# Selective scan, top-2 expert mixture, causal attention and gated feed-forward layers

A Trainium2 kernel in Tile, and a series of changes to it. Each change is traced through the code, then its result is given.

The kernel handles four sequences of 512 tokens in two phases, and generators interleave the instructions of the different stages. In the first phase `scan` steps through 16 states per sequence. ScalarE forms the decays, TensorE spreads inputs and accumulates into `yps`, and `close`, `route` and `scatter` send token rows to `sorted_x` for the experts. In the second phase `maxima` finds each query's largest causal score. `exps` recomputes transposed scores with that maximum subtracted, masks them and exponentiates into twelve `p` slots, and `weigh` multiplies the result by the values. Tracked accesses to each tile order the engines, slots are released after the last access, and a few manual dependences and the `manual_schedule` blocks fix further order.

## The inputs

The reference program's inputs, by name, type and shape:

~~~text
L0_attn_a_hidden_states: float32 [4, 512, 128]
L0_attn_a_rms1_w: float32 [128]
L0_attn_a_rms2_w: float32 [128]
L0_attn_a_in_proj_w: float32 [128, 512]
L0_attn_a_conv_w: float32 [256, 1, 4]
L0_attn_a_conv_b: float32 [256]
L0_attn_a_x_proj_w: float32 [256, 96]
L0_attn_a_dt_proj_w: float32 [64, 256]
L0_attn_a_dt_proj_b: float32 [256]
L0_attn_a_A_log: float32 [256, 16]
L0_attn_a_D_skip: float32 [256]
L0_attn_a_out_proj_w: float32 [256, 128]
L0_attn_a_router_w: float32 [128, 8]
L0_attn_a_Wg: float32 [8, 128, 512]
L0_attn_a_Wu: float32 [8, 128, 512]
L0_attn_a_Wd: float32 [8, 512, 128]
L0_attn_b_W_dq: float32 [64, 128]
L0_attn_b_W_uq: float32 [128, 64]
L0_attn_b_W_dkv: float32 [64, 128]
L0_attn_b_W_uk: float32 [128, 64]
L0_attn_b_W_uv: float32 [128, 64]
L0_attn_b_W_o: float32 [128, 128]
L0_ffn_w_gate: int32 [384, 128]
L0_ffn_w_up: int32 [384, 128]
L0_ffn_w_down: int32 [128, 384]
~~~

## The kernel

This version passes the check below. Parts that the changes do not touch are left out, as marked.

~~~python
from contextlib import ExitStack
import concourse.bass as bass
import concourse.tile as tile
from concourse import mybir
from concourse.masks import make_identity
from concourse._compat import with_exitstack
F32 = mybir.dt.float32
I32 = mybir.dt.int32
BF16 = mybir.dt.bfloat16
AF = mybir.ActivationFunctionType
ALU = mybir.AluOpType
AX = mybir.AxisListType
PSUM = bass.MemoryType.PSUM
P = 128
B, L, C = 4, 512, 128
NT = L // P
EI, NS, KW, DTR = 256, 16, 4, 64
NE = EI // P
NEXP, FF = 8, 512
NFC = FF // P
HID = 384
NHC = HID // P
NH, HS, KVL = 16, 8, 64
NG = 4
EPS = 1e-5
WBUFS = 2
PBUFS = 12
GROUPS = [[0], [1], [2, 3]]
BIG = 3.0e38
ENG = mybir.EngineType
ORDERED = {ENG.PE, ENG.DVE, ENG.Activation, ENG.SP}
@with_exitstack
def block_kernel(ctx, tc, x, rms1_w, rms2_w, in_proj_w, conv_w, conv_b, x_proj_w,
# ... lines 34 to 36 left out
    const = ctx.enter_context(tc.tile_pool(name="const", bufs=1))
    keep = ctx.enter_context(tc.tile_pool(name="keep", bufs=B))
    small = ctx.enter_context(tc.tile_pool(name="small", bufs=4))
    xs = [keep.tile([P, NT, C], F32, tag="x", name=f"x{b}") for b in range(B)]
    for b in range(1):
        nc.sync.dma_start(xs[b], x[b].rearrange("(t p) c -> p t c", p=P))
    def load(name, shape, src, eng=None, dt=F32, pool=const):
        t = pool.tile(shape, dt, tag=name, name=name)
        (eng or nc.sync).dma_start(t, src)
        return t
    def column(v, n):
        return v.rearrange("(c p o) -> p c o", p=P, o=1)
# ... lines 49 to 54 left out
    ident = const.tile([P, P], F32, tag="ident", name="ident")
    make_identity(nc, ident)
    cmask = const.tile([P, P], F32, tag="cmask", name="cmask")
    nc.gpsimd.memset(cmask, 0.0)
    nc.gpsimd.affine_select(
        out=cmask, in_=cmask, pattern=[[-1, P]],
        compare_op=ALU.is_ge, fill=-BIG, base=0, channel_multiplier=1,
    )
    cmaskT = const.tile([P, P], F32, tag="cmaskT", name="cmaskT")
    nc.gpsimd.memset(cmaskT, 0.0)
    nc.gpsimd.affine_select(
        out=cmaskT, in_=cmaskT, pattern=[[1, P]],
        compare_op=ALU.is_ge, fill=-BIG, base=0, channel_multiplier=-1,
    )
    rank_i = const.tile([P, NEXP], I32, tag="rank_i", name="rank_i")
    nc.gpsimd.iota(rank_i, pattern=[[-1, NEXP]], base=NEXP, channel_multiplier=0)
    rank = const.tile([P, NEXP], F32, tag="rank", name="rank")
    nc.vector.tensor_copy(rank, rank_i)
    below = const.tile([3, L], BF16, tag="below", name="below")
    nc.gpsimd.memset(below, -1.0)
    identb = const.tile([P, P], BF16, tag="identb", name="identb")
    nc.vector.tensor_copy(identb, ident)
    maskq = const.tile([P, P], BF16, tag="maskq", name="maskq")
    nc.vector.tensor_copy(maskq, cmask)
    maskk = const.tile([P, P], BF16, tag="maskk", name="maskk")
    nc.vector.tensor_copy(maskk, cmaskT)
    ones = const.tile([P, P], BF16, tag="ones", name="ones")
    nc.gpsimd.memset(ones, 1.0)
    before = const.tile([P, P], BF16, tag="before", name="before")
    nc.gpsimd.affine_select(
        out=before, in_=ones, pattern=[[1, P]],
        compare_op=ALU.is_gt, fill=0.0, base=0, channel_multiplier=-1,
    )
    NTILES = [2 * NT * len(g) + NEXP - 1 for g in GROUPS]
    ROWS = [NT * len(g) * P for g in GROUPS]
    MOST = max(NTILES)
    ones32 = const.tile([P, NEXP], F32, tag="ones32", name="ones32")
    nc.gpsimd.memset(ones32, 1.0)
    restart = const.tile([P, NEXP, NT], F32, tag="restart", name="restart")
    nc.gpsimd.memset(restart, 1.0)
    nc.gpsimd.memset(restart[:, :, 0:1], 0.0)
    tile_i = const.tile([P, MOST], I32, tag="tile_i", name="tile_i")
    nc.gpsimd.iota(tile_i, pattern=[[1, MOST]], base=0, channel_multiplier=0)
    tile_f = const.tile([P, MOST], F32, tag="tile_f", name="tile_f")
    nc.vector.tensor_copy(tile_f, tile_i)
    regions = {}
    for r in sorted(set(ROWS)):
        region_i = const.tile([P, NEXP], I32, tag=f"region_i{r}", name="region_i")
        nc.gpsimd.iota(region_i, pattern=[[r, NEXP]], base=0, channel_multiplier=0)
        regions[r] = const.tile([P, NEXP], F32, tag=f"region{r}", name="region")
        nc.vector.tensor_copy(regions[r], region_i)
    fwg = const.tile([P, HID], F32, tag="fwg", name="fwg")
    fwu = const.tile([P, HID], F32, tag="fwu", name="fwu")
    fwd = const.tile([P, NHC, C], F32, tag="fwd", name="fwd")
    def rsqrt(v, n, pool=small, tag="rs", r=None):
        if r is None:
            r = pool.tile([P, n], F32, tag=f"{tag}{n}", name="rs_r")
        t = pool.tile([P, n], F32, tag=f"{tag}t{n}", name="rs_t")
        nc.vector.tensor_scalar(
            t.bitcast(I32), v.bitcast(I32), 1, None, ALU.logical_shift_right
        )
        nc.vector.tensor_scalar(
# ... lines 117 to 123 left out
    def moments(src, mv=None):
        if mv is None:
            mv = small.tile([P, NT, 2], F32, tag="mv", name="mv")
        st = small.tile([P, NT, 6], F32, tag="st", name="st")
        for t in range(NT):
            nc.vector.bn_stats(st[:, t, :], src[:, t, :])
        for t in range(NT):
            nc.vector.bn_aggr(mv[:, t, :], st[:, t, :])
        return mv
    def less(mean, r, n, pool=small, tag="nm", to=None):
        if to is None:
            to = pool.tile([P, n], F32, tag=f"{tag}{n}", name="nm")
        nc.vector.scalar_tensor_tensor(to, mean, -1.0, r, ALU.mult, ALU.mult)
        return to
    def scaled(dst, src, r, nm):
        for t in range(NT):
            nc.scalar.activation(
                dst[:, t, :], src[:, t, :], AF.Identity,
                scale=r[:, t : t + 1], bias=nm[:, t : t + 1],
            )
    def transposed(ps, dst, src, scale=None):
        pt = ps.tile([P, L], F32, tag="mm" if ps is ps_m else "sc", name="pt")
        for t in range(NT):
            nc.tensor.transpose(pt[:, t * P : (t + 1) * P], src[:, t, :], ident)
        if scale is None:
            nc.scalar.copy(dst, pt)
        else:
            nc.scalar.activation(dst, pt, AF.Copy, scale=scale)
    hs = {}
    base = [keep.tile([P, NT, C], F32, tag="base", name=f"base{b}") for b in range(B)]
    gates = [keep.tile([P, NT, 2], F32, tag="gates", name=f"gates{b}") for b in range(B)]
    hits = [keep.tile([P, NT, 2, NEXP], F32, tag="hits", name=f"hits{b}") for b in range(B)]
    rows = [keep.tile([P, NT, 2], I32, tag="rows", name=f"rows{b}") for b in range(B)]
    rows_y = [keep.tile([P, NT, 2], I32, tag="rows_y", name=f"rows_y{b}") for b in range(B)]
    place = {b: (g, i) for g, seqs in enumerate(GROUPS) for i, b in enumerate(seqs)}
    dram0 = ctx.enter_context(tc.tile_pool(name="m_dram", bufs=1, space=bass.MemoryType.DRAM))
    sorted_x = [
        dram0.tile([NEXP * ROWS[g], C], F32, tag=f"xg{g}", name=f"xg{g}") for g in range(len(GROUPS))
    ]
    sorted_y = [
        dram0.tile([NTILES[g] * P, C], F32, tag=f"yg{g}", name=f"yg{g}") for g in range(len(GROUPS))
    ]
    ps = ps_m = ctx.enter_context(tc.tile_pool(name="ps_m", bufs=1, space=PSUM))
    ps_s = ctx.enter_context(tc.tile_pool(name="ps_s", bufs=2, space=PSUM))
    wt = ctx.enter_context(tc.tile_pool(name="tiles", bufs=2))
    def tmp(name, shape, dt=F32, n=P):
        return wt.tile([n] + shape, dt, tag=name, name=name)
    taken = {}
    def number(b):
# ... lines 173 to 176 left out
        pr = ps.tile([P, 2, NT, NEXP], F32, tag="mm", name="prank")
        for i, m in enumerate((before, ones)):
            nc.tensor.matmul(
                pr[:, i].rearrange("p j e -> p (j e)"), m, both.rearrange("p j e -> p (j e)"),
                start=True, stop=True,
# ... lines 182 to 208 left out
        nc.vector.tensor_copy(rows[b], rowf)
    def scatter(b):
        g = place[b][0]
        yield
        for t in range(NT):
            for k in range(2):
                done = nc.gpsimd.indirect_dma_start(
                    sorted_x[g], bass.IndirectOffsetOnAxis(ap=rows[b][:, t, k : k + 1], axis=0),
                    hs[b][:, t, :], None,
                ).ins
                tc.declare_no_dep(done, group=f"rows{g}", reason="no two tokens have the same row")
                tc.add_to_no_dep_group(f"rows{g}", done)
                if k and t < NT - 1:
                    yield
                    yield
# ... lines 224 to 266 left out
    def halved(dst, th, g, other):
        nc.vector.scalar_tensor_tensor(th, th, 1.0, g, ALU.add, ALU.mult)
        nc.vector.scalar_tensor_tensor(dst, th, 0.5, other, ALU.mult, ALU.mult)
    def experts(g):
# ... lines 271 to 280 left out
        for i in range(-1, n + 3):
# ... lines 282 to 284 left out
            if i - 2 in hidden:
                th, pg, pu = hidden.pop(i - 2)
                hT = wt.tile([P, NFC, P], F32, tag="mh", name="mh")
# ... lines 288 to 291 left out
            if i + 1 < n:
# ... lines 293 to 297 left out
                xt[k] = wt.tile([P, C], F32, tag="xt", name="xt", bufs=3)
                nc.sync.dma_start(xt[k], sorted_x[g][bass.ds(at, P), :])
            if 0 <= i < n:
                e = of.pop(i)
                wgu[i] = w = wt.tile([P, 2, FF], F32, tag="wgu", name="wgu", bufs=WBUFS)
                nc.sync.dma_start(w[:, 0, :], Wg[bass.ds(e, 1)].rearrange("o p f -> p (o f)"))
                nc.sync.dma_start(w[:, 1, :], Wu[bass.ds(e, 1)].rearrange("o p f -> p (o f)"))
                wd[i] = wt.tile([P, NFC, C], F32, tag="wd", name="wd", bufs=3)
# ... lines 306 to 308 left out
            if i in xt:
                pt = ps.tile([P, P], F32, tag="mm", name="mpt")
                nc.tensor.transpose(pt, xt.pop(i), ident)
                xT[i] = wt.tile([P, P], F32, tag="xTm", name="xTm")
                nc.scalar.activation(xT[i], pt, AF.Copy, scale=r2w[:, 0, :])
            if i - 1 in xT:
                rows_in, w = xT.pop(i - 1), wgu.pop(i - 1)
                pgu = []
                for k in range(2):
                    pp = ps_s.tile([P, NFC, P], F32, tag="sc", name=("mpg", "mpu")[k])
# ... lines 319 to 324 left out
                th = wt.tile([P, NFC, P], F32, tag="th", name="thm")
                nc.scalar.activation(th, pgu[0], AF.Tanh, scale=0.5)
                hidden[i - 1] = th, *pgu
            if i - 2 in wd:
                w = wd.pop(i - 2)
                pd = ps.tile([P, P], F32, tag="mm", name="mpd")
# ... lines 331 to 334 left out
                ys[i - 2] = wt.tile([P, C], F32, tag="ym", name="ym")
                nc.scalar.copy(ys[i - 2], pd)
            yield
    def combine(b):
        g = place[b][0]
        got = []
        for t in range(NT + 2):
# ... lines 342 to 348 left out
            for k in range(2 if t < NT else 0):
                yk = wt.tile([P, C], F32, tag="yk", name="yk", bufs=6)
# ... lines 351 to 357 left out
    def layernorm(dst, src):
        mv = moments(src)
        yield
        yield
        v = small.tile([P, NT], F32, tag="v", name="ln_v")
        nc.vector.tensor_scalar(v, mv[:, :, 1], EPS, None, ALU.add)
        r = rsqrt(v, NT)
        scaled(dst, src, r, less(mv[:, :, 0], r, NT))
        yield
    def ffn(src, dst):
        xn = wt.tile([P, NT, C], F32, tag="xn", name="xn", bufs=1)
        yield from layernorm(xn, src)
        xT = wt.tile([P, L], F32, tag="xT", name="xT", bufs=1)
        transposed(ps, xT, xn)
        yield
        hT = wt.tile([P, NHC, L], F32, tag="fh", name="fh", bufs=1)
        for f in range(NHC + 1):
# ... lines 375 to 381 left out
            pg = ps_s.tile([P, L], F32, tag="sc", name="pg")
            nc.tensor.matmul(pg, fwg[:, cols], xT, start=True, stop=True)
            pu = ps_s.tile([P, L], F32, tag="sc", name="pu")
            nc.tensor.matmul(pu, fwu[:, cols], xT, start=True, stop=True)
            th = wt.tile([P, L], F32, tag="th", name="th")
            nc.scalar.activation(th, pg, AF.Tanh, scale=0.5)
            yield
        pd = ps.tile([P, NT, C], F32, tag="mm", name="fpd")
# ... lines 390 to 395 left out
        o = wt.tile([P, NT, C], F32, tag="xn", name="fo", bufs=1)
# ... lines 397 to 399 left out
    def first_ffn(b):
        yield from ffn(base[b], xs[b])
    def last(b):
        yield from ffn(base[b], base[b])
        nc.sync.dma_start(out[b].rearrange("(t p) c -> p t c", p=P), base[b])
    class Stream:
        def __init__(self, *gens):
            self.gens, self.half, self.wants = list(gens), 0, None
        def add(self, *gens):
            self.gens += gens
        def begin(self):
            if self.half:
                return
            while self.gens:
                self.wants = next(self.gens[0], self)
                if self.wants is not self:
                    self.half = 1
                    return
                self.gens.pop(0)
        def end(self):
            self.half = 0
            next(self.gens[0], None)
        def rest(self):
            for g in self.gens:
                yield from g
    stores = {}
    def project(b):
        xn = wt.tile([P, NT, C], F32, tag="xn", name="axn", bufs=1)
        yield from layernorm(xn, xs[b])
        xT = wt.tile([P, L], F32, tag="xT", name="axT", bufs=1)
# ... lines 430 to 432 left out
        pq = ps.tile([P, L], F32, tag="mm", name="pq")
        nc.tensor.matmul(pq, w_qk[0], xT, start=True, stop=True)
        qk = wt.tile([P, L], F32, tag="qk", name="qk")
        nc.scalar.copy(qk, pq)
        yield
        q_d = dram0.tile([3, HS, NH, L], BF16, tag="q_d", name="q_d", bufs=2)
        k_d = dram0.tile([3, 3, HS, NH, L], BF16, tag="k_d", name="k_d", bufs=2)
        for half in range(2):
            yield
            rows = slice(half * KVL, (half + 1) * KVL)
            pq = ps.tile([P, L], F32, tag="mm", name="pu")
            nc.tensor.matmul(pq, w_up[rows, :], qk[rows, :], start=True, stop=True)
            full = wt.tile([P, L], F32, tag="full", name="full", bufs=1)
            parts = wt.tile([P, 3, L], BF16, tag="parts", name="parts", bufs=1)
# ... lines 447 to 459 left out
    w_up = const.tile([P, C], F32, tag="w_up", name="w_up")
    veff = const.tile([P, C], F32, tag="veff", name="veff")
    vs = [
        const.tile([P, NT, NH * (HS + 1) + 32], F32, tag=f"va{i}", name=f"va{i}") for i in range(2)
    ]
    def prepare():
        by_head = w_up.rearrange("p (d h) -> p h d", h=NH)
        nc.vector.tensor_copy(by_head[0:KVL], w_uq.rearrange("p (h d) -> p h d", d=HS))
        pk = ps.tile([P, L], F32, tag="mm", name="pk")
        nc.tensor.matmul(pk[:, 0:C], w_uq, w_dq, start=True, stop=True)
        m1 = const.tile([P, C], F32, tag="m1", name="m1")
        nc.scalar.copy(m1, pk[:, 0:C])
        yield
        pk = ps.tile([P, L], F32, tag="mm", name="pk")
# ... lines 474 to 476 left out
        pk = ps.tile([P, L], F32, tag="mm", name="pk")
# ... lines 478 to 482 left out
    def turn(*streams):
        for stream in streams:
            stream.begin()
        halves(streams)
    def halves(streams):
        free = True
        for stream in streams:
            if stream.half and (free or stream.wants != "sc"):
                free = free and stream.wants != "sc"
                stream.end()
    closing, tokens, tiles = Stream(), Stream(), Stream()
    def start(b):
        g, i = place[b]
        if i == len(GROUPS[g]) - 1:
            tiles.add(experts(g), onward(g))
        return
        yield
    def onward(g):
        for b in GROUPS[g]:
            tokens.add(combine(b), first_ffn(b), project(b))
        return
        yield
    with ExitStack() as first:
        w1 = first.enter_context(tc.tile_pool(name="s1", bufs=1))
        w2 = first.enter_context(tc.tile_pool(name="s2", bufs=2))
        w3 = first.enter_context(tc.tile_pool(name="s3", bufs=3))
        dram1 = first.enter_context(tc.tile_pool(name="s_dram", bufs=2, space=bass.MemoryType.DRAM))
        ps_x = first.enter_context(tc.tile_pool(name="ps_x", bufs=1, space=PSUM))
        ps_b = first.enter_context(tc.tile_pool(name="ps_b", bufs=1, space=PSUM))
        ps_y = first.enter_context(tc.tile_pool(name="ps_y", bufs=1, space=PSUM))
        h0, xi, sz, dt, bc, c_d, delta, du = {}, {}, {}, {}, {}, {}, {}, {}
        w_k = w1.tile([P, KW, EI], F32, tag="w_k", name="w_k")
        cwb = w3.tile([P, EI, KW], F32, tag="hc", name="cwb", bufs=3)
        nc.sync.dma_start(cwb, conv_w.rearrange("e o k -> o e k").to_broadcast([P, EI, KW]))
        A = load("A", [P, NE, NS], A_log.rearrange("(c p) n -> p c n", p=P))
# ... lines 518 to 523 left out
        w_qk.append(const.tile([P, 2 * KVL], F32, tag="w_qk", name="w_qk"))
# ... lines 525 to 531 left out
        hT = w1.tile([P, L + KW - 1], F32, tag="hT", name="hT")
        nc.gpsimd.memset(hT[:, 0 : KW - 1], 0.0)
        decays = []
        for i in range(3):
            da = w1.tile([P, NE, L], F32, tag=f"da{i}", name=f"da{i}")
            nc.gpsimd.memset(da[:, 1, 0:1], 0.0)
            decays.append(da)
        mv0 = w1.tile([P, B, NT, 2], F32, tag="mv0", name="mv0")
        norms = {}
        for k in ("r", "m"):
            norms[k] = w1.tile([P, 2, B, NT], F32, tag=k, name=k)
        def deviations(seqs):
            lo, n = seqs[0], len(seqs)
            mean, var = (mv0[:, lo : lo + n, :, k] for k in range(2))
            v = w1.tile([P, 2, n, NT], F32, tag=f"v{n}", name="v0")
            nc.vector.tensor_scalar(v[:, 0], var, EPS, None, ALU.add)
            nc.vector.tensor_scalar(v[:, 1], var, 1.0 + EPS, EPS * EPS, ALU.mult, ALU.add)
            r = w1.tile([P, 2, n, NT], F32, tag=f"vr{n}", name="vr")
            rsqrt(v.rearrange("p k b t -> p (k b t)"), 2 * n * NT, w1, f"ln{n}",
                  r.rearrange("p k b t -> p (k b t)"))
            for k in range(2):
                nc.vector.tensor_copy(norms["r"][:, k, lo : lo + n], r[:, k])
                nc.vector.scalar_tensor_tensor(
                    norms["m"][:, k, lo : lo + n], mean, -1.0, r[:, k], ALU.mult, ALU.mult
                )
        def early():
            for b in range(2, B):
                moments(xs[b], mv0[:, b])
                yield
                yield
            deviations(range(2, B))
            yield
            zero = w1.tile([P, NE * L], F32, tag="y", name="zero")
            nc.gpsimd.memset(zero, 0.0)
            yield
            pieces = []
            for g, xg in enumerate(sorted_x):
                part = 2 * NT * NEXP * P // 4
                pieces += [xg[i * part : (i + 1) * part] for i in range(NEXP * ROWS[g] // part)]
            for k, to in enumerate(pieces):
                if k % 2 == 0:
                    yield
                nc.sync.dma_start(
                    to.rearrange("(p r) c -> p (r c)", p=P),
                    zero.unsqueeze(1).to_broadcast([P, to.shape[0] * C // P // (NE * L), NE * L]),
                )
                if k % 2:
                    yield
            raw = None
            for dst, src in (
                (fwg, w_gateT), (fwu, w_upT), (fwd, w_downT.rearrange("(c p) m -> p c m", p=P)),
                (None, None),
            ):
                if raw is not None:
                    nc.vector.tensor_scalar(raw[0], raw[1], 1.0 / 127.0, None, ALU.mult)
                yield
                if dst is not None:
                    raw = dst, w1.tile(list(dst.shape), I32, tag="y", name="raw")
                    nc.sync.dma_start(raw[1], src)
                yield
        def prepared():
            yield
            yield
            for _ in prepare():
                yield
                yield
        def front(b):
            hn = wt.tile([P, NT, C], F32, tag="xn", name="hn", bufs=1)
# ... lines 600 to 603 left out
            xi[b] = w2.tile([P, NE, L], F32, tag="xi", name=f"xi_{b}")
            sz[b] = w2.tile([P, NE, L], F32, tag="sz", name=f"sz_{b}")
            pms = []
            for e in range(NE):
                pm = ps_s.tile([P, L], F32, tag="sc", name="pm")
# ... lines 609 to 624 left out
            for e in range(NE):
                pm = ps_s.tile([P, L], F32, tag="sc", name="pm")
# ... lines 627 to 631 left out
            h0[b] = w2.tile([P, NT, C], F32, tag="h0", name=f"h0_{b}")
            scaled(h0[b], xs[b], norms["r"][:, 0, b], norms["m"][:, 0, b])
            yield "sc"
            pm = ps_s.tile([P, L], F32, tag="sc", name="pdt")
# ... lines 636 to 640 left out
            dt[b] = w1.tile([DTR, L], F32, tag="dt", name="dt")
# ... lines 642 to 644 left out
            pm = ps_s.tile([P, L], F32, tag="sc", name="pbc")
# ... lines 646 to 650 left out
            bc[b] = w2.tile([96, L], BF16, tag="bc", name=f"bc_{b}")
            rest = w1.tile([96, L], F32, tag="bc_rest", name="bc_rest")
            mid = w1.tile([96, L], BF16, tag="bc_mid", name="bc_mid")
            cr = w1.tile([96, L], F32, tag="bc_c", name="bc_c")
            nc.scalar.copy(bc[b], pm[0:96, :])
            nc.scalar.copy(cr, pm[0:96, :])
            c_d[b] = dram1.tile([NS, L], F32, tag="c_d", name="c_d")
            nc.sync.dma_start(c_d[b], cr[NS : 2 * NS, :])
            yield
            y = w1.tile([P, NE, L], F32, tag="sp_y", name="sp_y")
            d = w1.tile([P, NE, L], F32, tag="sp_d", name="sp_d")
            delta[b] = dl = w2.tile([P, NE, L], F32, tag="delta", name=f"delta_{b}")
            du[b] = r = w2.tile([P, NE, L], F32, tag="du", name=f"du_{b}")
            yield "sc"
            for e in range(NE):
                pd = ps_s.tile([P, L], F32, tag="sc", name="pd")
# ... lines 667 to 693 left out
        def decay(s):
            b, n = divmod(s, NS)
            dec[s] = da = decays[s % 3]
            for e in range(NE):
                nc.scalar.activation(
                    da[:, e, e:], delta[b][:, e, e:], AF.Exp, scale=A[:, e, n : n + 1]
                )
            cs = w3.tile([P, L], F32, tag="cs", name="cs", bufs=3)
            nc.sync.dma_start(cs, c_d[b][n : n + 1, :].to_broadcast([P, L]))
            taps[s] = [cs]
        def spread(s):
            b, n = divmod(s, NS)
            pb = ps_b.tile([P, L], F32, tag="pb", name="pb")
            nc.tensor.matmul(
                pb, pick[:, n : n + 1].to_broadcast([96, P]), bc[b], start=True, stop=True
            )
            taps[s].append(pb)
        def accumulate(s, hc):
            b, n = divmod(s, NS)
            if n == 0:
                yps[b] = ps_y.tile([P, NE, L], F32, tag="yp", name="yp")
            for e in range(NE):
                nc.tensor.matmul(
                    yps[b][:, e, :], ident, hc[:, e, :], start=(n == 0), stop=(n == NS - 1)
                )
# ... lines 719 to 721 left out
        def queued(ins):
            traced = nc.cur_bb.bb.instructions
            if mark:
                at = next(k for k in reversed(range(len(traced))) if traced[k] is mark[0])
                between = [i for i in traced[at + 1 :] if i.engine == ENG.Pool and i is not ins]
                for i in between:
                    tc.add_manual_dep(i, mark[0].name, order, reason="behind the step's product")
                for i in between or mark:
                    tc.add_manual_dep(ins, i.name, order, reason="before the step's product")
            mark[:] = [ins]
        def product(s):
            nc.vector.tensor_tensor(
                bxs[s], du[s // NS], taps[s][1].unsqueeze(1).to_broadcast([P, NE, L]), ALU.mult
            )
        bxs = {}
        def scan(s, streams):
            if s == 0:
# ... lines 739 to 741 left out
                bxs[0] = ps_x.tile([P, NE, L], F32, tag="bx", name="bx")
# ... lines 743 to 747 left out
            hst = w3.tile([P, NE, L], F32, tag="hst", name="hst", bufs=2)
# ... lines 749 to 759 left out
            hc = w3.tile([P, NE, L], F32, tag="hc", name="hc", bufs=3)
            done = nc.gpsimd.tensor_tensor(
                hc, hst, cs.unsqueeze(1).to_broadcast([P, NE, L]), ALU.mult
            ).ins
            queued(done)
            if beside:
                tc.add_manual_dep(done, beside[-1].name, behind, reason="behind the small ones")
            taps.pop(s)
            late.append((s, hc))
            if s + 1 < B * NS:
                bxs[s + 1] = ps_x.tile([P, NE, L], F32, tag="bx", name="bx")
                product(s + 1)
            halves(streams)
        def close(b):
            yield
            yp = yps.pop(b)
            y = w1.tile([P, NE, L], F32, tag="y", name="y")
            for e in range(NE):
                nc.vector.scalar_tensor_tensor(
                    y[:, e, :], xi[b][:, e, :], Dk[:, e, :], yp[:, e, :], ALU.mult, ALU.add
                )
            nc.gpsimd.tensor_tensor(y, y, sz[b], ALU.mult)
            yield
            yield
            po = ps.tile([P, NT, C], F32, tag="mm", name="po")
            for t in range(NT):
                for e in range(NE):
                    nc.tensor.matmul(
                        po[:, t, :], y[:, e, t * P : (t + 1) * P], w_op[:, e, :],
                        start=(e == 0), stop=(e == NE - 1),
                    )
            yield
            h2 = wt.tile([P, NT, C], F32, tag="h2", name="h2", bufs=1)
            nc.vector.tensor_tensor(h2, po, h0[b], ALU.add)
            hs[b] = wt.tile([P, NT, C], F32, tag="hs", name=f"hs{b}")
            ss = small.tile([P, NT], F32, tag="ss", name="ss")
            for t in range(NT):
                nc.scalar.activation(
                    hs[b][:, t, :], h2[:, t, :], AF.Square, accum_out=ss[:, t : t + 1]
                )
            yield
            nc.gpsimd.tensor_tensor(base[b], xs[b], h2, ALU.add)
            yield
            v = small.tile([P, NT], F32, tag="v", name="rms_v")
            nc.vector.tensor_scalar(v, ss, 1.0 / C, EPS, ALU.mult, ALU.add)
            r = rsqrt(v, NT)
            for t in range(NT):
                nc.scalar.activation(
                    hs[b][:, t, :], h2[:, t, :], AF.Copy, scale=r[:, t : t + 1]
                )
            yield
            hsT = wt.tile([P, L], F32, tag="hsT", name="hsT", bufs=1)
            transposed(ps, hsT, hs[b], r2w[:, 0, :])
            yield
            pl = ps.tile([P, NT, NEXP], F32, tag="mm", name="pl")
            for t in range(NT):
                nc.tensor.matmul(
                    pl[:, t, :], hsT[:, t * P : (t + 1) * P], w_rt, start=True, stop=True
                )
            lg = small.tile([P, NT, NEXP], F32, tag="lg", name="lg")
            nc.scalar.copy(lg, pl)
            yield
            yield
            yield from route(b, lg)
            yield from number(b)
        def route(b, lg):
            def tmp(name, n=NEXP):
                return small.tile([P, NT, n], F32, tag=name, name=name)
            def wide(a):
                return a.to_broadcast([P, NT, NEXP])
            best = tmp("best", 1)
            ez = tmp("ez")
            key = tmp("key")
            first = tmp("first", 1)
            sel, hot = (hits[b][:, :, k, :] for k in range(2))
            ranks = rank.unsqueeze(1).to_broadcast([P, NT, NEXP])
            nc.vector.tensor_reduce(best[:, :, 0], lg, AX.X, ALU.max)
            nc.vector.tensor_tensor(ez, lg, wide(best), ALU.subtract)
            nc.scalar.activation(ez, ez, AF.Exp)
            for k, hit in enumerate((sel, hot)):
                if k:
                    nc.vector.tensor_reduce(best[:, :, 0], lg, AX.X, ALU.max)
                nc.vector.tensor_tensor(key, lg, wide(best), ALU.is_equal)
                nc.vector.tensor_tensor(key, key, ranks, ALU.mult)
                nc.vector.tensor_reduce(first[:, :, 0], key, AX.X, ALU.max)
                nc.vector.tensor_tensor(hit, key, wide(first), ALU.is_equal)
                if not k:
                    nc.vector.scalar_tensor_tensor(lg, hit, -BIG, lg, ALU.mult, ALU.add)
# ... lines 848 to 855 left out
        with tc.manual_schedule(engines=ORDERED):
            moments(xs[0], mv0[:, 0])
            deviations([0])
            for k in range(KW):
                nc.vector.tensor_tensor(w_k[:, k, :], w_in[:, 0:EI], cwb[:, :, k], ALU.mult)
            first = front(0)
            next(first)
            next(first)
            moments(xs[1], mv0[:, 1])
            deviations([1])
            w_bc = w1.tile([P, NE, 3, 2 * NS], F32, tag="w_bc", name="w_bc")
            nc.vector.tensor_copy(
                w_bc, w_xp[:, :, DTR:].unsqueeze(2).to_broadcast([P, NE, 3, 2 * NS])
            )
            pick32 = w1.tile([96, 2 * NS], F32, tag="pick32", name="pick32")
            nc.vector.tensor_reduce(
                pick32, ident[0:96, 0:96].rearrange("p (g c) -> p c g", g=3), AX.X, ALU.add
            )
            pick = w1.tile([96, 2 * NS], BF16, tag="pick", name="pick")
            nc.vector.tensor_copy(pick, pick32)
            nc.scalar.activation(A, A, AF.Exp)
            nc.vector.tensor_scalar(A, A, -1.0, None, ALU.mult)
            for _ in first:
                pass
            rest, ahead = Stream(early()), Stream()
            streams = [ahead, closing, tokens, tiles, rest]
            for b in range(B):
                if b:
                    closing.add(close(b - 1), start(b - 1), scatter(b - 1))
                for n in range(NS):
                    if n == 0 and b + 1 < B:
                        ahead.add(front(b + 1))
                    if n == 8 and b == 0:
                        closing.add(prepared())
                    scan(b * NS + n, streams)
        with tc.manual_schedule(engines=ORDERED):
            accumulate(*late.pop(0))
            closing.add(close(B - 1), start(B - 1), scatter(B - 1))
            for _ in range(3):
                turn(closing, tokens, tiles)
    with ExitStack() as second:
        def pool(name, bufs, **more):
            return second.enter_context(
                tc.tile_pool(name=name, bufs=bufs, reuse_waits="tile", **more)
            )
        w1, w2 = pool("a1", 1), pool("a2", 2)
        dram = second.enter_context(
            tc.tile_pool(name="a_dram", bufs=2, space=bass.MemoryType.DRAM)
        )
        ps_q, ps_t = pool("ps_q", 2, space=PSUM), pool("ps_t", 2, space=PSUM)
        ps_o = pool("ps_o", 1, space=PSUM)
        NP9 = 9 * HS
        NU = NH // 2
        UNITS = 2 * B
        qs, ks = [], []
        for i in range(3):
            qs.append(w1.tile([96, NU, L], BF16, tag=f"qs{i}", name=f"qs{i}"))
            k = w1.tile([96, NU, L], BF16, tag=f"ks{i}", name=f"ks{i}")
            nc.sync.dma_start(
                k[NP9 : NP9 + 3, :, :], below.unsqueeze(1).to_broadcast([3, NU, L])
            )
            ks.append(k)
        def values(b):
            va, qk = vs[b % 2], stores[b][2]
            pv = ps.tile([P, NT, C], F32, tag="mm", name="pv")
            for t in range(NT):
                nc.tensor.matmul(
                    pv[:, t, :], qk[KVL:P, t * P : (t + 1) * P], veff[KVL:P, :], start=True, stop=True
                )
            nc.scalar.copy(
                va[:, :, 0 : NH * (HS + 1)].rearrange("p t (h r) -> p t h r", h=NH)[:, :, :, 0:HS],
                pv.rearrange("p t (h d) -> p t h d", d=HS),
            )
        def fill(u):
            b, h0 = u // 2, (u % 2) * NU
            q_d, k_d, _ = stores[b]
            for i in range(3):
                at = slice(3 * HS * i, 3 * HS * (i + 1))
                for stack, of in ((qs[u % 3], q_d), (ks[u % 3], k_d[i])):
                    nc.sync.dma_start(
                        stack[at], of[:, :, h0 : h0 + NU, :].rearrange("j d h l -> (j d) h l")
                    )
        def maxima(u):
            q, k = qs[u % 3], ks[u % 3]
            mx = w2.tile([P, NT, NU], F32, tag="mx", name="mx")
            taken = None
            for t in range(NT):
                w = (t + 1) * P
                n = L // w
                for h0 in range(0, NU, n):
                    if taken:
                        nc.vector.tensor_reduce(*taken, AX.X, ALU.max)
                    sc = ps_q.tile([P, L], F32, tag="sq", name="sc")
                    for h in range(h0, h0 + n):
                        c = (h - h0) * w
                        nc.tensor.matmul(
                            sc[:, c : c + w], q[0:NP9, h, t * P : w], k[0:NP9, h, 0:w],
                            start=(h == h0), stop=False, skip_group_check=True,
                        )
                    nc.tensor.matmul(
                        sc[:, 0 : n * w].rearrange("p (h k) -> p h k", k=w)[:, :, t * P : w],
                        identb, maskq.unsqueeze(1).to_broadcast([P, n, P]),
                        start=False, stop=True, skip_group_check=True,
                    )
                    taken = (
                        mx[:, t, h0 : h0 + n], sc[:, 0 : n * w].rearrange("p (h k) -> p h k", k=w)
                    )
                    yield
            nc.vector.tensor_reduce(*taken, AX.X, ALU.max)
            parts = w2.tile([P, NT, 3, NU], BF16, tag="mparts", name="mparts")
            rest = w2.tile([P, NT, NU], F32, tag="mrest", name="mrest")
# ... lines 967 to 971 left out
            pm = ps.tile([3 * NU, L], BF16, tag="mm", name="pmx")
            for t in range(NT):
                nc.tensor.transpose(
                    pm[:, t * P : (t + 1) * P], parts[:, t].rearrange("p i h -> p (i h)"), identb
                )
            mT = w2.tile([3 * NU, L], BF16, tag="mT", name="mT")
            nc.scalar.copy(mT, pm)
            m_d = dram.tile([3, NU, L], BF16, tag="m_d", name="m_d")
            nc.gpsimd.dma_start(m_d.rearrange("i h l -> (i h) l"), mT)
            nc.gpsimd.dma_start(q[NP9 : NP9 + 3, :, :], m_d)
            yield
        scale = float(HS) ** -0.5
        probs, ready, yn = {}, {}, {}
        def exps(G):
            u, h0 = G // 2, 4 * (G % 2)
            q, k = qs[u % 3], ks[u % 3]
            probs[G] = got = [{} for _ in range(4)]
            for blocks in (
                [(0, 0, 0)], [(1, 0, 0)], [(2, 0, 0)], [(3, 0, 0)],
                [(0, 1, 0), (0, 3, L - P)], [(1, 1, 0), (1, 3, L - P)],
                [(2, 1, 0), (2, 3, L - P)], [(3, 1, 0), (3, 3, L - P)],
                [(0, 2, 0), (1, 2, 2 * P)], [(2, 2, 0), (3, 2, 2 * P)],
            ):
                pt = ps_t.tile([P, L], F32, tag="st", name="st")
                p = w2.tile([P, L], F32, tag="p", name="p", bufs=PBUFS)
                for j, kt, c in blocks:
                    rows = slice(kt * P, (kt + 1) * P)
                    nc.tensor.matmul(
                        pt[:, c : c + L - kt * P], k[0 : NP9 + 3, h0 + j, rows],
                        q[0 : NP9 + 3, h0 + j, kt * P : L],
                        start=(c == 0), stop=False, skip_group_check=True,
                    )
                    got[j][kt] = p[:, c : c + L - kt * P]
                n, step = len(blocks), blocks[-1][2] // P or 1
                nc.tensor.matmul(
                    pt.rearrange("p (a c) -> p a c", c=P)[:, 0 : step * (n - 1) + 1 : step, :],
                    identb, maskk.unsqueeze(1).to_broadcast([P, n, P]),
                    start=False, stop=True, skip_group_check=True,
                )
                ready[G] = nc.scalar.activation(p, pt, AF.Exp, scale=scale).ins
                yield
        def weigh(G):
            b, g = divmod(G, NG)
            got, last_exp = probs.pop(G), ready.pop(G)
            yield
            po = ps_o.tile([P, L], F32, tag="po", name="po")
            with tc.high_priority():
                for kt in range(NT):
                    for j in range(4):
                        c = (4 * g + j) * (HS + 1)
                        ins = nc.tensor.matmul(
                            po[32 * j : 32 * j + 32, kt * P : L], vs[b % 2][:, kt, c : c + 32],
                            got[j][kt], start=(kt == 0), stop=(kt == NT - 1),
                        ).ins
                        if kt == 0:
                            tc.add_manual_dep(ins, last_exp.name, behind, reason="heads side by side")
            yield
            yield
            yT = w2.tile([P, L], F32, tag="ayT", name="ayT")
            nc.scalar.copy(yT, po)
            yield
            pt = ps.tile([P, NT, 4, 32], F32, tag="mm", name="pyt")
            for t in range(NT):
                nc.tensor.transpose(
                    pt[:, t].rearrange("p h r -> p (h r)"), yT[:, t * P : (t + 1) * P], ident
                )
            y = w2.tile([P, NT, 4, 32], F32, tag="yt", name="yt")
            nc.scalar.copy(y, pt)
            yield
            yield
            if g == 0:
                yn[b] = w2.tile([P, NT, NH, HS], F32, tag="yn", name="yn")
            rec = w2.tile([P, NT, 4, 1], F32, tag="rec", name="rec")
            nc.vector.reciprocal(rec, y[:, :, :, HS : HS + 1])
            nc.vector.tensor_tensor(
                yn[b][:, :, 4 * g : 4 * g + 4, :],
                rec.to_broadcast([P, NT, 4, HS]), y[:, :, :, 0:HS], ALU.mult,
            )
            if g == NG - 1:
                nc.gpsimd.tensor_tensor(
                    base[b], xs[b], yn.pop(b).rearrange("p t h d -> p t (h d)"), ALU.add
                )
            yield
        def run(*gens):
            gens = list(gens)
            while gens:
                for g in list(gens):
                    if next(g, gens) is gens:
                        gens.remove(g)
        def chain(*gens):
            for g in gens:
                yield from g
        def times(n, gen):
            while True:
                for _ in range(n):
                    if next(gen, times) is times:
                        return
                yield
        ends = Stream()
        streams = closing, tokens, tiles, ends
        begin = {3: (0,), 5: (1,), 7: (2,)}
        rate = {0: 0.7, 1: 0.7, 2: 0.7, 3: 0.7, 4: 0.7}
        filled, credit = 2, 0.0
        while 0 not in stores:
            turn(*streams)
        fill(0)
        fill(1)
        for _ in range(2):
            turn(*streams)
        for _ in times(2, maxima(0)):
            turn(*streams)
        for G in range(2 * UNITS + 1):
            u = G // 2
            if G % 2 == 0:
                ends.add(*(last(b) for b in begin.get(u, ())))
                while filled < min(u + 3, UNITS) and filled // 2 in stores:
                    fill(filled)
                    filled += 1
                if u < UNITS and u % 2 == 0:
                    values(u // 2)
                while u + 1 < UNITS and filled <= u + 1:
                    turn(*streams)
                    if filled // 2 in stores:
                        fill(filled)
                        filled += 1
                more = maxima(u + 1) if u + 1 < UNITS else iter(())
            scores = exps(G) if G < 2 * UNITS else iter(())
            weighed = weigh(G - 1) if 1 <= G else iter(())
            for step in range(10):
                credit += rate.get(u, 0.5)
                beside = credit >= 1.0
                if beside:
                    credit -= 1.0
                    for stream in streams:
                        stream.begin()
                next(scores, None)
                for _ in range(1 + step % 2):
                    next(more, None)
                next(weighed, None)
                if beside:
                    halves(streams)
# ... lines 1113 to 1118 left out
_A = "L0_attn_a_"
_B = "L0_attn_b_"
_F = "L0_ffn_"
_INS = [
    ("x", _A + "hidden_states", False),
    ("rms1_w", _A + "rms1_w", False),
    ("rms2_w", _A + "rms2_w", False),
    ("in_proj_w", _A + "in_proj_w", False),
    ("conv_w", _A + "conv_w", False),
# ... lines 1128 to 1149 left out
def kernel(**inputs):
# ... lines 1151 to 1157 left out
    for name, of, flip in _INS:
# ... lines 1159 to 1161 left out
        args.append(nc.dram_tensor(f"in_{name}_dram", a.shape, _mybir.dt.from_np(a.dtype), kind="ExternalInput").ap())
    args.append(nc.dram_tensor("out_0_dram", (B, L, C), F32, kind="ExternalOutput").ap())
# ... lines 1164 to 1168 left out
~~~

## The check

Each version is built for the chip and then run in the instruction-level simulator with its race detector on. The run must end, and the outputs must be finite and agree with the reference within bounds. A version can fail by a data race (a PSUM bank conflict among them), a semaphore race, a deadlock, NaN or inf, wrong values, a read of memory that it has not written, or a refusal by the build. The simulator fills memory that was never written with NaN and refuses most reads of bytes that still belong to an earlier tile. Tile gives a tile its slot at its first write; tiles of one tag take their slots in the order in which the code first writes them, while other ready work may be reordered; a deadlock over slots is found when the kernel is built.

## Change 1, to the kernel above

~~~diff
--- before.py
+++ after.py
@@ -999,7 +999,7 @@
                     nc.tensor.matmul(
                         pt[:, c : c + L - kt * P], k[0 : NP9 + 3, h0 + j, rows],
                         q[0 : NP9 + 3, h0 + j, kt * P : L],
-                        start=(c == 0), stop=False, skip_group_check=True,
+                        start=(c == 0), stop=((j, kt, c) == blocks[-1]), skip_group_check=True,
                     )
                     got[j][kt] = p[:, c : c + L - kt * P]
                 n, step = len(blocks), blocks[-1][2] // P or 1
~~~

The last score matmul of each block list in `exps` now carries `stop=True`, ahead of the `identb`/`maskk` matmul that also carries it. Two things are to be checked: whether that mask matmul, with `start=False`, still adds onto the scores in `pt` after the earlier stop, and whether `(j, kt, c) == blocks[-1]` holds only for the last score matmul written to each `pt`.

For `[(1, 1, 0), (1, 3, L - P)]` the first score matmul has `start=True` and writes columns 0 to 383 of `pt`. The second has `start=False` and writes columns 384 to 511, so both lie in one 2 KiB bank. The `identb`/`maskk` matmul comes next, also with `start=False`. The Trainium skill (PSUM — Partial Sum Buffer) states that a last-matmul flag acts like no flag, and that written bits stay set until the next first-matmul flag on that bank and quadrant. No start lies between the scores and the mask, so the mask matmul finds set bits at blocks 0 and 3 and adds.

The ten block lists hold one or two tuples each. A single tuple is its own last element. In a pair the tuples differ in `c`, and in `j` or `kt` as well, so the comparison is false for the first and true for the second. Each list has its own `pt`, so exactly one score matmul per tile carries the stop. `AF.Exp` reads `pt` after the mask matmul, its last traced writer.

Verdict: it passes the check.

Result: the version passed the check.

## Change 2, to the kernel above

~~~diff
--- before.py
+++ after.py
@@ -1015,16 +1015,15 @@
             got, last_exp = probs.pop(G), ready.pop(G)
             yield
             po = ps_o.tile([P, L], F32, tag="po", name="po")
-            with tc.high_priority():
-                for kt in range(NT):
-                    for j in range(4):
-                        c = (4 * g + j) * (HS + 1)
-                        ins = nc.tensor.matmul(
-                            po[32 * j : 32 * j + 32, kt * P : L], vs[b % 2][:, kt, c : c + 32],
-                            got[j][kt], start=(kt == 0), stop=(kt == NT - 1),
-                        ).ins
-                        if kt == 0:
-                            tc.add_manual_dep(ins, last_exp.name, behind, reason="heads side by side")
+            for kt in range(NT):
+                for j in range(4):
+                    c = (4 * g + j) * (HS + 1)
+                    ins = nc.tensor.matmul(
+                        po[32 * j : 32 * j + 32, kt * P : L], vs[b % 2][:, kt, c : c + 32],
+                        got[j][kt], start=(kt == 0), stop=(kt == NT - 1),
+                    ).ins
+                    if kt == 0:
+                        tc.add_manual_dep(ins, last_exp.name, behind, reason="heads side by side")
             yield
             yield
             yT = w2.tile([P, L], F32, tag="ayT", name="ayT")
~~~

The matmuls in `weigh` that form `po` are now traced at ordinary priority, without `tc.high_priority()`. Two things are to be checked: whether the twelve slots of tag `p` are still released by `weigh` in time for the activations of the next `exps`, and whether each matmul into `po` still follows the writes of the `got[j][kt]` that it reads.

Each `exps(G)` writes ten tiles of tag `p`, and `PBUFS = 12`. In every step `next(scores, None)` precedes `next(weighed, None)`. `weigh(G - 1)` yields once in step 0 and traces its sixteen matmuls in step 1, when `exps(G)` has traced two tiles: 10 + 2 = 12 slots. The third tile, in step 2, is the first that needs a slot back, and its readers are already traced.

Those matmuls need the `p` tiles of `G - 1`, `vs` and the one `po` slot, which the `yT` copy of `weigh(G - 2)` freed in the previous iteration. None needs a new `p` slot. Scores may run ahead by the two `st` slots; a third `pt` waits for an activation that itself waits for these matmuls. No circle closes at either priority.

`got[j][kt]` is a slice of the `p` that `nc.scalar.activation` writes, so each matmul carries a tracked read-after-write dependence on it. The `add_manual_dep` on `last_exp` remains for `kt == 0`. Overlapping writes to `po` stay in `kt` order. Priority only picks among ready instructions.

Verdict: it passes the check.

Result: the version passed the check.

## Change 3, on top of change 2

~~~diff
--- before.py
+++ after.py
@@ -74,10 +74,6 @@
     nc.gpsimd.memset(below, -1.0)
     identb = const.tile([P, P], BF16, tag="identb", name="identb")
     nc.vector.tensor_copy(identb, ident)
-    maskq = const.tile([P, P], BF16, tag="maskq", name="maskq")
-    nc.vector.tensor_copy(maskq, cmask)
-    maskk = const.tile([P, P], BF16, tag="maskk", name="maskk")
-    nc.vector.tensor_copy(maskk, cmaskT)
     ones = const.tile([P, P], BF16, tag="ones", name="ones")
     nc.gpsimd.memset(ones, 1.0)
     before = const.tile([P, P], BF16, tag="before", name="before")
@@ -950,12 +946,11 @@
                         c = (h - h0) * w
                         nc.tensor.matmul(
                             sc[:, c : c + w], q[0:NP9, h, t * P : w], k[0:NP9, h, 0:w],
-                            start=(h == h0), stop=False, skip_group_check=True,
+                            start=(h == h0), stop=(h == h0 + n - 1), skip_group_check=True,
                         )
-                    nc.tensor.matmul(
-                        sc[:, 0 : n * w].rearrange("p (h k) -> p h k", k=w)[:, :, t * P : w],
-                        identb, maskq.unsqueeze(1).to_broadcast([P, n, P]),
-                        start=False, stop=True, skip_group_check=True,
+                    seen = sc[:, 0 : n * w].rearrange("p (h k) -> p h k", k=w)[:, :, t * P : w]
+                    nc.vector.tensor_tensor(
+                        seen, seen, cmask.unsqueeze(1).to_broadcast([P, n, P]), ALU.add
                     )
                     taken = (
                         mx[:, t, h0 : h0 + n], sc[:, 0 : n * w].rearrange("p (h k) -> p h k", k=w)
@@ -999,14 +994,13 @@
                     nc.tensor.matmul(
                         pt[:, c : c + L - kt * P], k[0 : NP9 + 3, h0 + j, rows],
                         q[0 : NP9 + 3, h0 + j, kt * P : L],
-                        start=(c == 0), stop=False, skip_group_check=True,
+                        start=(c == 0), stop=((j, kt, c) == blocks[-1]), skip_group_check=True,
                     )
                     got[j][kt] = p[:, c : c + L - kt * P]
                 n, step = len(blocks), blocks[-1][2] // P or 1
-                nc.tensor.matmul(
-                    pt.rearrange("p (a c) -> p a c", c=P)[:, 0 : step * (n - 1) + 1 : step, :],
-                    identb, maskk.unsqueeze(1).to_broadcast([P, n, P]),
-                    start=False, stop=True, skip_group_check=True,
+                seen = pt.rearrange("p (a c) -> p a c", c=P)[:, 0 : step * (n - 1) + 1 : step, :]
+                nc.vector.tensor_tensor(
+                    seen, seen, cmaskT.unsqueeze(1).to_broadcast([P, n, P]), ALU.add
                 )
                 ready[G] = nc.scalar.activation(p, pt, AF.Exp, scale=scale).ins
                 yield
~~~

The causal masks are now added to `sc` and `pt` in PSUM by VectorE from `cmask` and `cmaskT`, replacing the matmuls with `maskq` and `maskk`, whose tiles go. Two things are to be checked: whether each `seen` names exactly the diagonal blocks in its mask's orientation, and whether each add comes after all the score matmuls and before the `tensor_reduce` or `AF.Exp` that reads it.

In `maxima`, partitions are queries and the columns `t * P : w` of each head are the diagonal keys. `cmask` keeps 0 where partition minus column is at least 0 and holds `-BIG` elsewhere, which hides keys after the query. In `exps`, partitions are keys, and `cmaskT` keeps column minus partition at least 0. There `step` is 1, 3 or 2, so `seen` names block 0, blocks 0 and 3, or blocks 0 and 2, exactly where each score block begins. Both orientations match.

Each add is traced after the score matmuls of its tile and reads and writes the same bank, so tracked dependences place it behind them. In `maxima`, `taken` is assigned after the add and reduced on a later pass or after the loops; in `exps`, the activation follows the add and reads all of `pt`.

Each add has one PSUM input and one SBUF input and writes fp32, which VectorE allows. A finite score plus -3.0e38 stays finite, and multiplied by `scale`, about 0.354, it gives an exponential of zero. The removed tiles lose their two reading matmuls in the same diff.

Verdict: it passes the check.

Result: the version passed the check.

## Change 4, on top of change 3

~~~diff
--- before.py
+++ after.py
@@ -994,7 +994,7 @@
                     nc.tensor.matmul(
                         pt[:, c : c + L - kt * P], k[0 : NP9 + 3, h0 + j, rows],
                         q[0 : NP9 + 3, h0 + j, kt * P : L],
-                        start=(c == 0), stop=((j, kt, c) == blocks[-1]), skip_group_check=True,
+                        start=(c == 0), stop=False, skip_group_check=True,
                     )
                     got[j][kt] = p[:, c : c + L - kt * P]
                 n, step = len(blocks), blocks[-1][2] // P or 1
~~~

Every score matmul in `exps` now has `stop=False`, while the mask is still added to `pt` by VectorE. Two things are to be checked: whether `pt` may be read by `nc.vector.tensor_tensor` and `AF.Exp` when no matmul into it carries a stop, and whether `start=(c == 0)` still leaves each block of `pt` holding only its own scores.

`pt` receives one or two score matmuls per block list, and then `nc.vector.tensor_tensor` and `nc.scalar.activation` access the same tile. Both are ordered behind the matmuls by tracked accesses to `pt`, which attach to the instructions and not to a flag. The Trainium skill (PSUM — Partial Sum Buffer) states that the last-matmul flag has no observable effect and that a synchronised read in the middle of an accumulation group is allowed. `skip_group_check=True` stands on every score matmul. The data is therefore readable without a stop.

The first matmul of each list has `c == 0`, so its start clears the written bits of the whole bank in all four quadrants, since 128 keys fill 128 partitions. In a pair, the second matmul begins at column 384 after 384 columns, or at column 256 after 256. Its bits are clear, so it overwrites whatever the slot held.

The two ranges are disjoint and together cover 512 columns. The VectorE add then changes only the diagonal blocks, and `AF.Exp` reads complete, masked scores.

Verdict: it passes the check.

Result: the version passed the check.

## Change 5, to the kernel above

~~~diff
--- before.py
+++ after.py
@@ -853,7 +853,12 @@
             nc.vector.tensor_tensor(ez, ez, hot, ALU.mult)
             nc.vector.tensor_reduce(tot[:, :, 0], ez, AX.X, ALU.add)
             nc.vector.tensor_tensor(gates[b][:, :, 1:2], tot, gates[b][:, :, 0:1], ALU.mult)
+        def warm(n):
+            pw = ps_x.tile([P, NE, L], F32, tag="bx", name="warm")
+            for _ in range(n):
+                nc.tensor.matmul(pw[:, 0, 0:P], ident, ident, start=True, stop=True)
         with tc.manual_schedule(engines=ORDERED):
+            warm(16)
             moments(xs[0], mv0[:, 0])
             deviations([0])
             for k in range(KW):
@@ -873,15 +878,13 @@
             )
             pick = w1.tile([96, 2 * NS], BF16, tag="pick", name="pick")
             nc.vector.tensor_copy(pick, pick32)
-            nc.scalar.activation(A, A, AF.Exp)
-            nc.vector.tensor_scalar(A, A, -1.0, None, ALU.mult)
             for _ in first:
                 pass
             rest, ahead = Stream(early()), Stream()
             streams = [ahead, closing, tokens, tiles, rest]
             for b in range(B):
                 if b:
-                    closing.add(close(b - 1), start(b - 1), scatter(b - 1))
+                    closing.add(close(b - 1), start(b - 1))
                 for n in range(NS):
                     if n == 0 and b + 1 < B:
                         ahead.add(front(b + 1))
~~~

Sixteen matmuls into a `bx` tile are added at the start, the two instructions that turn `A` into its negated exponential are removed, and `scatter(b - 1)` leaves the loop's `closing.add`. Two things are to be checked: whether `A` holds the negated exponential of `A_log` when `decay` reads it, and whether `sorted_x` holds every sequence's rows when `experts` reads it.

`A = load("A", ...)` copies `A_log` from DRAM, and the deleted pair was `nc.scalar.activation(A, A, AF.Exp)` followed by the multiplication by -1.0. `decay` passes `A[:, e, n : n + 1]` as the scale of `AF.Exp` over `delta[b]`. With the pair, every scale is negative and a nonnegative step gives a decay no greater than 1. Without it the scale is the raw `A_log`, and a positive entry times a large step passes 88.7. The activation that reads `delta` of sequence 0 then writes infinity.

`sorted_x` is the second fault. `scatter` is now added only for `B - 1`, so the rows of sequences 0, 1 and 2 keep the zeros that `early` stores, and `experts` would read zeros in their place. It is met later: `start(0)` is added when `b` is 1, after the scan calls for steps 0 to 15.

The `warm` tile takes the single `bx` slot, has no reader and is followed by `bxs[0]`, so it does no harm. The infinite decay comes first.

Verdict: it produces NaN or inf.

Result: the version produced NaN or inf.

~~~text
NonfiniteError: dt.float32@delta_0_374_set:[[1024, 128], [1, 512]]_acted has 2 nonfinite elements, 0.0030517578125%
~~~

## Change 6, to the kernel above

~~~diff
--- before.py
+++ after.py
@@ -1003,10 +1003,9 @@
                     )
                     got[j][kt] = p[:, c : c + L - kt * P]
                 n, step = len(blocks), blocks[-1][2] // P or 1
-                nc.tensor.matmul(
-                    pt.rearrange("p (a c) -> p a c", c=P)[:, 0 : step * (n - 1) + 1 : step, :],
-                    identb, maskk.unsqueeze(1).to_broadcast([P, n, P]),
-                    start=False, stop=True, skip_group_check=True,
+                seen = pt.rearrange("p (a c) -> p a c", c=P)[:, 0 : step * (n - 1) + 1 : step, :]
+                nc.vector.tensor_tensor(
+                    seen, seen, cmaskT.unsqueeze(1).to_broadcast([P, n, P]), ALU.add
                 )
                 ready[G] = nc.scalar.activation(p, pt, AF.Exp, scale=scale).ins
                 yield
~~~

In `exps` a VectorE add of `cmaskT` into `pt` replaces the closing matmul of `identb` and `maskk`, and the score matmuls keep `stop=False`. Two things are to be checked: whether `pt` may be read by VectorE and ScalarE when no matmul into it carries a stop, and whether `seen` names exactly the diagonal blocks that `cmaskT` must mask before `AF.Exp`.

`pt` gets one or two score matmuls with `stop=False`, then `nc.vector.tensor_tensor` on `seen`, then `AF.Exp` on the whole tile. Tracked accesses to `pt` put the add behind the matmuls and the activation behind the add. The Trainium skill (PSUM — Partial Sum Buffer) states that the last-matmul flag has no observable effect and that a partial sum may be read when synchronised. The score matmuls keep `skip_group_check=True`, so both engines read settled data without a stop.

Partitions of `pt` are the keys `kt * P` onward, and each block's columns are queries from `kt * P` to `L`, so its first 128 columns are the diagonal. Those begin at column 0, or at 0 and 384, or at 0 and 256. `step` becomes 1, 3 or 2, and `seen` picks blocks 0, 0 and 3, or 0 and 2.

`cmaskT` is 0 where column minus partition is at least 0, meaning the query is not before the key, and -3.0e38 elsewhere. Only `seen` lies in PSUM among the inputs, and the output is fp32. Masked scores exponentiate to zero.

Verdict: it passes the check.

Result: the version passed the check.

## Change 7, to the kernel above

~~~diff
--- before.py
+++ after.py
@@ -950,12 +950,11 @@
                         c = (h - h0) * w
                         nc.tensor.matmul(
                             sc[:, c : c + w], q[0:NP9, h, t * P : w], k[0:NP9, h, 0:w],
-                            start=(h == h0), stop=False, skip_group_check=True,
+                            start=(h == h0), stop=(h == h0 + n - 1), skip_group_check=True,
                         )
-                    nc.tensor.matmul(
-                        sc[:, 0 : n * w].rearrange("p (h k) -> p h k", k=w)[:, :, t * P : w],
-                        identb, maskq.unsqueeze(1).to_broadcast([P, n, P]),
-                        start=False, stop=True, skip_group_check=True,
+                    seen = sc[:, 0 : n * w].rearrange("p (h k) -> p h k", k=w)[:, :, t * P : w]
+                    nc.vector.tensor_tensor(
+                        seen, seen, cmask.unsqueeze(1).to_broadcast([P, n, P]), ALU.add
                     )
                     taken = (
                         mx[:, t, h0 : h0 + n], sc[:, 0 : n * w].rearrange("p (h k) -> p h k", k=w)
~~~

In `maxima` a VectorE add of `cmask` into `sc` replaces the matmul of `identb` and `maskq`, and the last head's score matmul now carries the stop. Two things are to be checked: whether the add runs after every score matmul into `sc` and before the deferred `tensor_reduce` of `taken`, and whether `seen` names each head's diagonal block in the orientation of `cmask`.

Within one pass of `maxima` the order traced is the `tensor_reduce` of the previous `taken`, the score matmuls into a new `sc`, the add, and the assignment of `taken`. The add reads and writes `sc`, so tracked dependences place it after all `n` matmuls, and the reduce of that `sc` comes a pass later, or after the loops for the last one. Tag `sq` has two slots, and each older tile's reduce is traced before the next `sc` is written. Mask and reduce keep their order.

The rows of `sc` are the queries `t * P` to `w - 1`; each head owns `w` columns of keys. `seen` cuts each head to columns `t * P : w`, a 128 by 128 diagonal block, with `n` of 4, 2, 1 and 1. `cmask` is 0 where partition minus column is at least 0, so keys after the query receive -3.0e38.

The start at `h == h0` clears the bank's bits, so later heads overwrite their own columns. The add has one PSUM input, and the maximum passes over masked keys.

Verdict: it passes the check.

Result: the version passed the check.
